# Reordering the start of attention: expert totals and ranks issued earlier on the PE, with matching moves on ScalarE and VectorE

A Trainium2 kernel in raw Bass, reviewed for correctness before it was run.

## The reference

~~~python
import numpy as np
import jax
import jax.numpy as jnp
def _softmax(x, axis=-1):
    return jax.nn.softmax(x, axis=axis)
def _gelu(x):
    return jax.nn.gelu(x, approximate=True)
def _silu(x):
    return jax.nn.silu(x)
def _sigmoid(x):
    return jax.nn.sigmoid(x)
def _layernorm(x, axis=-1, eps=1e-05):
    m = jnp.mean(x, axis=axis, keepdims=True)
    v = jnp.var(x, axis=axis, keepdims=True)
    return (x - m) / jnp.sqrt(v + eps)
def _scatter_add(tgt, idx, src, axis=0):
    return tgt.at[idx].add(src)
def _segment_sum(src, seg, n):
    return jax.ops.segment_sum(src, seg, n)
kernel_name = 'mk_prb_d1_jaxref_r8_b8db9f'
def setup_inputs(seed: int=0):
    np.random.seed(seed)
    _w = jnp.asarray
    def _L0_attn_setup():
        import jax, jax.numpy as jnp
        import numpy as np
        WIDTH = 256
        NUM_HEADS = 16
        HEAD_DIM = WIDTH // NUM_HEADS
        ROPE_DIMS = HEAD_DIM // 2
        WINDOW = 64
        ROPE_BASE = 10000.0
        NEG_INF = -1000000000.0
        def apply_rope(x, dims, offset=0, base=ROPE_BASE):
            L = x.shape[2]
            half = dims // 2
            pos = (offset + jnp.arange(L)).astype(x.dtype)
            inv_freq = jnp.exp(-jnp.log(jnp.asarray(base, x.dtype)) * (jnp.arange(0, dims, 2).astype(x.dtype) / dims))
            theta = pos[:, None] * inv_freq[None, :]
            cos = jnp.cos(theta)[None, None]
            sin = jnp.sin(theta)[None, None]
            x1 = x[..., :half]
            x2 = x[..., half:dims]
            rest = x[..., dims:]
            rx1 = x1 * cos - x2 * sin
            rx2 = x1 * sin + x2 * cos
            return jnp.concatenate([rx1, rx2, rest], axis=-1)
        key = jax.random.key(seed)
        ks = jax.random.split(key, 6)
        B, L, D, hd = (2, 256, WIDTH, HEAD_DIM)
        x = jax.random.normal(ks[0], (B, L, D), dtype=jnp.float32)
        Wq = jax.random.normal(ks[1], (D, D), dtype=jnp.float32) * 0.02
        Wk = jax.random.normal(ks[2], (D, hd), dtype=jnp.float32) * 0.02
        Wv = jax.random.normal(ks[3], (D, hd), dtype=jnp.float32) * 0.02
        Wo = jax.random.normal(ks[4], (D, D), dtype=jnp.float32) * 0.02
        bo = jax.random.normal(ks[5], (D,), dtype=jnp.float32) * 0.02
        return {'x': x, 'Wq': Wq, 'Wk': Wk, 'Wv': Wv, 'Wo': Wo, 'bo': bo}
    _L0_attn_in = _L0_attn_setup()
    def _L0_ffn_setup():
        import jax, jax.numpy as jnp
        import numpy as np
        B, T, D = (2, 128, 256)
        E, F, K = (64, 64, 4)
        S, HS = (2, 64 * 4)
        key = jax.random.key(seed)
        ks = jax.random.split(key, 9)
        s = 0.02
        f32 = jnp.float32
        return {'x': jax.random.normal(ks[0], (B, T, D), f32), 'router_w': jax.random.normal(ks[1], (D, E), f32) * s, 'router_bias': jnp.zeros((E,), f32), 'wg': jax.random.normal(ks[2], (E, D, F), f32) * s, 'wu': jax.random.normal(ks[3], (E, D, F), f32) * s, 'wd': jax.random.normal(ks[4], (E, F, D), f32) * s, 'swg': jax.random.normal(ks[5], (S, D, HS), f32) * s, 'swu': jax.random.normal(ks[6], (S, D, HS), f32) * s, 'swd': jax.random.normal(ks[7], (S, HS, D), f32) * s}
    _L0_ffn_in = _L0_ffn_setup()
    _d = {'L0_attn_x': _L0_attn_in['x'], 'L0_attn_Wq': _L0_attn_in['Wq'], 'L0_attn_Wk': _L0_attn_in['Wk'], 'L0_attn_Wv': _L0_attn_in['Wv'], 'L0_attn_Wo': _L0_attn_in['Wo'], 'L0_attn_bo': _L0_attn_in['bo'], 'L0_ffn_router_w': _L0_ffn_in['router_w'], 'L0_ffn_router_bias': _L0_ffn_in['router_bias'], 'L0_ffn_wg': _L0_ffn_in['wg'], 'L0_ffn_wu': _L0_ffn_in['wu'], 'L0_ffn_wd': _L0_ffn_in['wd'], 'L0_ffn_swg': _L0_ffn_in['swg'], 'L0_ffn_swu': _L0_ffn_in['swu'], 'L0_ffn_swd': _L0_ffn_in['swd']}
    _x0 = _d['L0_attn_x']
    _d['L0_attn_x'] = jax.random.normal(jax.random.fold_in(jax.random.key(seed), 1), (4, 512, 256), dtype=_x0.dtype)
    del _x0
    return _d
def reference(L0_attn_x, L0_attn_Wq, L0_attn_Wk, L0_attn_Wv, L0_attn_Wo, L0_attn_bo, L0_ffn_router_w, L0_ffn_router_bias, L0_ffn_wg, L0_ffn_wu, L0_ffn_wd, L0_ffn_swg, L0_ffn_swu, L0_ffn_swd):
    def _L0_attn_ref(x, Wq, Wk, Wv, Wo, bo):
        import jax, jax.numpy as jnp
        import numpy as np
        WIDTH = 256
        NUM_HEADS = 16
        HEAD_DIM = WIDTH // NUM_HEADS
        ROPE_DIMS = HEAD_DIM // 2
        WINDOW = 64
        ROPE_BASE = 10000.0
        NEG_INF = -1000000000.0
        def apply_rope(x, dims, offset=0, base=ROPE_BASE):
            L = x.shape[2]
            half = dims // 2
            pos = (offset + jnp.arange(L)).astype(x.dtype)
            inv_freq = jnp.exp(-jnp.log(jnp.asarray(base, x.dtype)) * (jnp.arange(0, dims, 2).astype(x.dtype) / dims))
            theta = pos[:, None] * inv_freq[None, :]
            cos = jnp.cos(theta)[None, None]
            sin = jnp.sin(theta)[None, None]
            x1 = x[..., :half]
            x2 = x[..., half:dims]
            rest = x[..., dims:]
            rx1 = x1 * cos - x2 * sin
            rx2 = x1 * sin + x2 * cos
            return jnp.concatenate([rx1, rx2, rest], axis=-1)
        B, L, D = x.shape
        H, hd = (NUM_HEADS, HEAD_DIM)
        scale = hd ** (-0.5)
        q = (x @ Wq).reshape(B, L, H, hd).transpose(0, 2, 1, 3)
        k = (x @ Wk).reshape(B, L, 1, hd).transpose(0, 2, 1, 3)
        v = (x @ Wv).reshape(B, L, 1, hd).transpose(0, 2, 1, 3)
        q = apply_rope(q, ROPE_DIMS)
        k = apply_rope(k, ROPE_DIMS)
        i = jnp.arange(L)[:, None]
        j = jnp.arange(L)[None, :]
        allowed = (i - j >= 0) & (i - j < WINDOW)
        mask = jnp.where(allowed, 0.0, NEG_INF).astype(x.dtype)
        scores = jnp.einsum('bhqd,bkd->bhqk', q, k[:, 0]) * scale
        scores = scores + mask[None, None]
        attn = jax.nn.softmax(scores, axis=-1)
        out = jnp.einsum('bhqk,bkd->bhqd', attn, v[:, 0])
        out = out.transpose(0, 2, 1, 3).reshape(B, L, D)
        return out @ Wo + bo
    def _L0_ffn_ref(x, router_w, router_bias, wg, wu, wd, swg, swu, swd):
        import jax, jax.numpy as jnp
        import numpy as np
        B, T, D = (2, 128, 256)
        E, F, K = (64, 64, 4)
        S, HS = (2, 64 * 4)
        b, t, d = x.shape
        flat = x.reshape(b * t, d)
        n = flat.shape[0]
        logits = flat @ router_w
        scores = jax.nn.softmax(logits, axis=-1)
        _, topk_idx = jax.lax.top_k(logits + router_bias, K)
        topk_scores = jnp.take_along_axis(scores, topk_idx, axis=-1)
        topk_scores = topk_scores / topk_scores.sum(axis=-1, keepdims=True)
        comb = jnp.zeros((n, E), dtype=flat.dtype).at[jnp.arange(n)[:, None], topk_idx].set(topk_scores)
        g = jax.nn.silu(jnp.einsum('nd,edf->nef', flat, wg))
        u = jnp.einsum('nd,edf->nef', flat, wu)
        routed = jnp.einsum('ne,nef,efd->nd', comb, g * u, wd)
        sg = jax.nn.silu(jnp.einsum('nd,sdh->nsh', flat, swg))
        su = jnp.einsum('nd,sdh->nsh', flat, swu)
        shared = jnp.einsum('nsh,shd->nd', sg * su, swd)
        return (routed + shared).reshape(b, t, d)
    x = L0_attn_x
    xn = _layernorm(x, axis=-1)
    x = x + _L0_attn_ref(xn, L0_attn_Wq, L0_attn_Wk, L0_attn_Wv, L0_attn_Wo, L0_attn_bo) + _L0_ffn_ref(xn, L0_ffn_router_w, L0_ffn_router_bias, L0_ffn_wg, L0_ffn_wu, L0_ffn_wd, L0_ffn_swg, L0_ffn_swu, L0_ffn_swd)
    return x
_drawn_inputs = setup_inputs
def setup_inputs(seed=0):
    import zlib
    import numpy as np
    out = dict(_drawn_inputs(seed))
    spreads = {'L0_ffn_router_bias': (0.0, 0.8)}
    factors = {'L0_attn_Wq': 8.0,
     'L0_attn_Wk': 8.0,
     'L0_attn_Wv': 3.671,
     'L0_attn_Wo': 3.648,
     'L0_attn_bo': 45.002,
     'L0_ffn_router_w': 8.0,
     'L0_ffn_wg': 8.0,
     'L0_ffn_wu': 8.0,
     'L0_ffn_wd': 8.0,
     'L0_ffn_swg': 8.0,
     'L0_ffn_swu': 8.0,
     'L0_ffn_swd': 8.0}
    for name, (base, spread) in spreads.items():
        noise = np.random.default_rng([zlib.crc32(name.encode()), seed]).standard_normal(out[name].shape)
        drawn = base * np.exp(spread * noise) if base else spread * noise
        out[name] = jnp.asarray(drawn.astype(out[name].dtype))
    for name, factor in factors.items():
        out[name] = (out[name] * factor).astype(out[name].dtype)
    return out
~~~

## The kernel before

This version passed the check below.

Parts that the change does not touch are left out, as marked.

~~~python
import itertools
from contextlib import ExitStack
import numpy as np
import concourse.bass as bass
from concourse import mybir
B, L, D = 4, 512, 256
H, HD = 16, 16
ROT = HD // 4
WINDOW = 64
ROPE_BASE = 10000.0
MASKED = -1.0e9
E, F, TOPK = 64, 64, 4
S, HS = 2, 256
P = 128
NT = B * L // P
TPB = L // P
NC = D // P
QB = P // WINDOW
NBLK = NT * TOPK + E - 1
GS = 4
NGRP = -(-NBLK // GS)
NQK = (H + 1) * HD
NPROJ = NQK + HD + E
FC = S * HS // P
QPARTS = (0, 0, 0, 1, 1, 2)
KPARTS = (0, 1, 2, 0, 1, 0)
SROWS = len(QPARTS) * HD
MROWS = 2
QROWS = 16
EDGE = QROWS - 1
NQG = P // QROWS
NEAR = WINDOW + EDGE
KROWS = SROWS + MROWS + 2 * EDGE
GT = 4
WE = 2 * NC * F
EPS = 1e-5
CODE = 64.0
LIFT = 2.0 ** 20
ROUND = 1.5 * 2.0 ** 23
BEYOND, TAKEN = 3.0e38, -3.0e38
def layout_constants():
# ... lines 42 to 46 left out
    f32 = {
# ... lines 48 to 50 left out
        "ends": np.tile(P * np.arange(E), (P, 1)),
        "row": P * part[:, None],
    }
    b16 = {
# ... lines 55 to 57 left out
        "ramp": np.tile(np.arange(P), (P, 1)),
# ... lines 59 to 64 left out
    sees = np.tile(sees.reshape(2 * EDGE, 1, QROWS), (1, NQG * H, 1)).reshape(2 * EDGE, NQG * H * QROWS)
# ... lines 66 to 85 left out
SEMAPHORES = (
    "x0 x1 x2 x3 edges picks c32 router wproj c16 bias scattered wsh wshd wo v1_0 v1_1 v1_2 v1_3 placed0 placed1 bo base_stored0 base_stored1 "
    "w0 w1 w2 w3 w4 w5 w6 w7 wdn0 wdn1 wdn2 wdn3 wdn4 wdn5 wdn6 wdn7 acc0 acc1 acc2 acc3 xrow0 xrow1 xrow2 xrow3 xrow4 xrow5 xrow6 xrow7 y0 y1 out "
    "x_T kvr proj q_T k_T by_query max_T by_key weighted o_T a_T shared projected g_T up down "
    "totals ranked expert_row attended "
    "root normed_act xT_out logit proj_q kv_out expo q_part q_out exp aT th gT_out silu y_out "
    "stats moments var scaled rs normed biased route member totals_read rank_read slots rows "
    "q_left diag wslice shifted gate k_out k_near o_out max mpart max_out rden a_tok ah hs h y_out_dve gT_dve expert_read with_x with_bo based sum "
    "v_fill fill prep roped k_split weights down_weights "
# ... lines 95 to 111 left out
def build(nc, x, Wq, Wk, Wv, Wo, bo, router_w, router_bias, wg, wu, wd, swg, swu, swd, c32, c16, edges, w32, w16, out):
    f32, bf16, f16 = mybir.dt.float32, mybir.dt.bfloat16, mybir.dt.float16
    i32, u32 = mybir.dt.int32, mybir.dt.uint32
    ALU, ACT, AX = mybir.AluOpType, mybir.ActivationFunctionType, mybir.AxisListType
    ctx = ExitStack()
    s = {n: ctx.enter_context(nc.semaphore("s_" + n)) for n in SEMAPHORES}
    def sb(name, shape, dt=f32):
        return ctx.enter_context(nc.sbuf_tensor(name, shape, dt))
    def in_steps(v, *dims):
        return bass.AP(v.tensor, v.offset, [list(v.ap[0])] + [list(d) for d in dims])
    psum = ctx.enter_context(nc.psum_tensor("bank", [P, 8 * 512], f32))
# ... lines 123 to 135 left out
    base_d = nc.dram_tensor("base_d", (NT, P, D), f32, kind="Internal").ap()
    xs_d = nc.dram_tensor("xs_d", (NT * P * TOPK, D), f32, kind="Internal").ap()
    y_d = nc.dram_tensor("y_d", (NBLK * P, D), f32, kind="Internal").ap()
# ... lines 139 to 153 left out
    EG = 8
    GW = EG * WE
# ... lines 156 to 161 left out
    VW = 2 * HD
# ... lines 163 to 173 left out
    SCORES_AT = ar.o // D
    NQ = 3
# ... lines 176 to 201 left out
    NX, NW = 8, 4
# ... lines 203 to 207 left out
    OTHER_DOWN = NT * TOPK // GS + 1
# ... lines 209 to 215 left out
    PICKS_AT = NT - 2
    aTb = yb[1][:, 0, :].rearrange("p (c n) -> p c n", c=NC)
    ob = [yb[1][:, 1 + i, :] for i in range(2)]
    XB = NT * TOPK
# ... lines 220 to 222 left out
    GN = GT * P
# ... lines 224 to 226 left out
    LATE_AT = af.o // D + E - 1
    acc = af.take(NT * D).rearrange("p (t d) -> p t d", t=NT)
    ACC_AT = af.o // D + E - 1
# ... lines 230 to 236 left out
    PER_T = QB * 2
    LOADS = {"wproj": 3 * 16, "wsh": 2 * S * 16, "wo": 4 * 16, "w": 2 * NC * 16, "wdn": 2 * 16}
    XT = lambda T: (T + 1) * PER_T
    last_fill = 1 + 2 + 2
    NHID = NT // GT * FC
    def shared_units():
        for i in range(NHID):
            yield "hidden", i
            if FC <= i < NHID - 2:
                yield "project", i - FC
        for T in range(NHID - 2 - FC, NT):
            yield "project", T
    gate_bank = lambda i: bank[(0, 1, 3)[i % 3]]
    up_bank = lambda i: bank[(4, 2, 7)[i % 3]]
    shared_bank = lambda T: bank[5 + T % 2][:, 0:D]
    FETCH_FIRST = 4
    SUM_FIRST = (10, 11, 12)
    FIRST = 10
    route_at = lambda T: 2 if T in (9, 13, 14) else 1
    EXPERT_ROW, EXPONENTS, BIAS_AT = 14, 4, 18
    SCATTERED_AT = lambda T: range(5)
    ROTATED_AT = {3: 8, 5: 10, 7: 12, 9: 14}
    roped_with = lambda T: T + 1 if T < 2 else 2 + T // 2
    NORM = ((0,), (1,), (2,), (3,))
    on_act = lambda T: T % TPB >= TPB // 2
    ready = lambda T: (s["normed_act" if on_act(T) else "normed"], T // TPB * (TPB // 2) + T % (TPB // 2) + 1)
    FIRST_LATE = 8
# ... lines 264 to 266 left out
    KVR = P
    KV_AT = 2
    kvr_of = lambda T: psum[:, KV_AT * 512 + T * KVR:KV_AT * 512 + (T + 1) * KVR]
    kvr_of_tiles = lambda lo, hi: psum[:, KV_AT * 512 + lo * KVR:KV_AT * 512 + hi * KVR].rearrange("p (t n) -> p t n", n=KVR)
    BUSY = 18
# ... lines 272 to 278 left out
    def tensor(pe):
# ... lines 280 to 312 left out
        def busy():
            pe.wait_ge(s["fill"], 1)
            for _ in range(BUSY):
                pe.matmul(bank[4][0:SROWS, 0:5 * SROWS].rearrange("p (t n) -> p t n", n=SROWS), ktok[:, 0, 0:SROWS],
                          ktok[:, 0:5, 0:SROWS], start=True, stop=True)
        def project(T):
            if T == 5:
                kvr_read()
# ... lines 321 to 328 left out
            ins.then_inc(s["proj"], 1)
        def stack(T, i):
            if T == 0 and i == 0:
                pe.wait_ge(s["c16"], 16)
# ... lines 333 to 394 left out
        def last_scores(w):
            T = NT - 1
# ... lines 397 to 445 left out
        def project_out(T):
# ... lines 447 to 453 left out
            wide_reader.append((s["with_x"], T + 1))
        def totals():
            small_free()
            for i in range(2):
                pe.wait_ge(s["member"], i + 1)
                for t in range(8):
                    ins = pe.matmul(small_bank[:, i * E:(i + 1) * E], k16["ones"], member[:, 8 * i + t, :],
                                    start=t == 0, stop=t == 7)
            ins.then_inc(s["totals"], 1)
            small_reader.append((s["totals_read"], 1))
        def rank(i):
            kvr_read()
            pe.wait_ge(s["member"], i + 1)
# ... lines 467 to 491 left out
                                xnT[:, c, g * GN:(g + 1) * GN], start=c == 0, stop=c == NC - 1)
            if half == 1:
                ins.then_inc(s["shared"], 1)
        def shared():
            for kind, i in shared_units():
                if kind == "hidden":
                    if i > 0:
                        hidden(i, 0)
                        hidden(i, 1)
                else:
                    T, t = i, i % GT
                    if T == 0:
                        pe.wait_ge(s["wshd"], 16)
                    if T >= 2:
                        pe.wait_ge(s["based"], T - 1)
                    pe.wait_ge(s["hs"], (T // GT + 1) * FC)
                    for k in range(FC):
                        ins = pe.matmul(shared_bank(T), hs[T // GT % 2][:, k, t * P:(t + 1) * P], wshd[:, k, :], start=k == 0,
                                        stop=k == FC - 1)
                    ins.then_inc(s["projected"], 1)
        def turn(b):
            pe.wait_ge(s[f"xrow{b % NX}"], (b // NX + 1) * 16)
            if b >= 2:
                sem, n = turned(b - 2)
                pe.wait_ge(sem, n)
            elif b == 0:
                pe.wait_ge(s["max"], XT(NT - 1))
            else:
                pe.wait_ge(s["q_out"], 2 * NT)
            o = turn_bank(b)
            for c in range(NC):
                ins = pe.transpose(o[:, c * P:(c + 1) * P], xrow[b % NX][:, c::NC], ident)
            ins.then_inc(s["g_T"], 1)
        def turns(lo, hi):
            for b in range(lo, hi):
                turn(b)
        block_reg = [[ctx.enter_context(pe.register(f"block{n}_{i}")) for i in range(GS)] for n in range(2)]
        def find(G):
            if G == 0:
                pe.wait_ge(s["wslice"], 1)
            pe.load(block_reg[G % 2], wslice[0:1, 2, G * GS:(G + 1) * GS])
        def up(i):
            G, j = divmod(i, GS)
            if i == GS:
                pe.wait_ge(s["exp"], XT(NT - 1))
            if i < XB:
                sem, n = turned(i)
                pe.wait_ge(sem, n)
            pe.wait_ge(s["weights"], i + 1)
            o = pe.snap(block_reg[G % 2][j], min_val=0, max_val=(XB - 1) * D)
            for c in range(NC):
                ins = pe.matmul(up_bank_of(G)[:, j * P:(j + 1) * P], wcur[i % NW][:, c * 2 * F:(c + 1) * 2 * F],
                                x_half[c][:, bass.ds(o, P)], start=c == 0, stop=c == NC - 1)
            ins.then_inc(s["up"], 1)
        def ups(G):
            for i in in_group(G):
                up(i)
        def down(G):
            if G == 0:
                pe.wait_ge(s["o_out"], NT)
                pe.wait_ge(s["exp"], XT(NT - 1))
            if G == 1:
                pe.wait_ge(s["aT"], NT)
                pe.wait_ge(s["with_x"], NT)
            pe.wait_ge(s["h"], G + 1)
            pe.wait_ge(s["down_weights"], in_group(G).stop)
            if G >= 2:
                pe.wait_ge(s["y_out"], 2 * (G - 1))
            for i in in_group(G):
                j = i % GS
                for half, o in enumerate(y_banks(G)):
                    rows64 = slice(half * F, (half + 1) * F)
                    ins = pe.matmul(o[:, j * P:(j + 1) * P], hT[G % 2][rows64, j * P:(j + 1) * P],
                                    down_weights_of(G)[j][rows64, :],
                                    start=True, stop=True)
                    if i == in_group(G).stop - 1:
                        ins.then_inc(s["down"], 1)
        busy()
        for T in range(NT):
            transpose_x(T)
            if T >= 1:
                keys_and_logits(T - 1)
            if T in (2, 4, 6, 8):
                project(T // 2 - 1)
            if T == 12:
                stack(0, 0)
            if T == 13:
                stack_k(0)
            if T == 14:
                stack(0, 1)
        keys_and_logits(NT - 1)
        stack_k(1)
        maxima(0, 0)
        project(4)
        stack(1, 0)
        maxima(0, 1)
        project(5)
        place(0)
        stack(1, 1)
        project(6)
        project(7)
        maxima(1, 0)
        totals()
        for i in range(2):
            rank(i)
        stack_k(2)
        for T in range(1, NT):
            if T > 1:
                maxima(T, 0)
            if T + 1 < NT:
                stack(T + 1, 0)
            if T > 1:
                tokens(T - 2)
            maxima(T, 1)
            scores(T - 1, 0, 0)
            scores(T - 1, 0, 1)
            if T + 1 < NT:
                stack(T + 1, 1)
            if T > 1:
                attention(T - 2)
            scores(T - 1, 1, 0)
            scores(T - 1, 1, 1)
            for t in late_tile(T):
                project(t)
            if T == EXPERT_ROW:
                expert_row()
            place(T)
            if T < NT - 1:
                weigh(T - 1, 0)
            if T + 2 < NT:
                stack_k(T + 2)
            if T < NT - 1:
                weigh(T - 1, 1)
            if 1 < T < NT - 1:
                project_out(T - 2)
        weigh(NT - 2, 0)
        last_scores(0)
        last_maxima(0)
        weigh(NT - 2, 1)
        project_out(NT - 3)
        turns(0, 2)
        last_scores(1)
        last_maxima(1)
        tokens(NT - 2)
        weigh(NT - 1, 0)
        turns(2, 4)
        weigh(NT - 1, 1)
        attention(NT - 2)
        turns(4, 6)
        project_out(NT - 2)
        tokens(NT - 1)
        find(0)
        up(0)
        up(1)
        turns(6, 8)
        up(2)
        up(3)
        find(1)
        attention(NT - 1)
        turns(8, FIRST)
        for G in range(1, NGRP + 1):
            if G == NGRP - 1:
                hidden(0, 0)
                down(G - 1)
            if G < NGRP:
                ups(G)
            if G < NGRP - 1:
                find(G + 1)
            if G == 1:
                project_out(NT - 1)
            for b in turns_of(G)[0]:
                turn(b)
            if G == NGRP:
                hidden(0, 1)
            if G != NGRP - 1:
                down(G - 1)
            for b in turns_of(G)[1]:
                turn(b)
        pe.wait_ge(s["with_x"], NT)
        shared()
    def scalar(act):
        act.dma_start(cf[:, :], c32).then_inc(s["c32"], 16)
        act.dma_start(wproj[:, :, NQK + HD:], rows(router_w)).then_inc(s["router"], 16)
        def root(n):
            ts = slice(NORM[n][0] * TPB, (NORM[n][-1] + 1) * TPB)
            act.wait_ge(s["var"], n + 1)
            act.activation(newt[:, ts], var[:, ts], ACT.Sqrt).then_inc(s["root"], 1)
        def normalize(T):
            b, t = divmod(T, TPB)
            act.wait_ge(s["scaled"], 2 * b + 2)
            act.activation(x_n[b][:, t, :], x_in[b][:, t, :], ACT.Identity, bias=newt[:, T:T + 1],
                           scale=rstd[:, T:T + 1]).then_inc(s["normed_act"], 1)
        def copy_xT(T):
            act.wait_ge(s["x_T"], T + 1)
            act.activation(xnT[:, :, T * P:(T + 1) * P], bank[T % 2][:, 0:D].rearrange("p (c n) -> p c n", c=NC),
                           ACT.Copy).then_inc(s["xT_out"], 1)
        def copy_q(T):
            act.wait_ge(s["proj"], T + 1)
            act.activation(qkv[:, T, 0:H * HD], proj_bank(T)[:, 0:H * HD], ACT.Copy, scale=0.5).then_inc(s["proj_q"], 1)
        def copy_kv(b):
# ... lines 692 to 695 left out
        def copy_logits(i):
            act.wait_ge(s["biased"], i + 1)
            act.activation(logit[:, 8 * i:8 * i + 8, :], kvr_of_tiles(8 * i, 8 * i + 8)[:, :, 2 * HD:2 * HD + E],
                           ACT.Copy).then_inc(s["logit"], 1)
        def cast(T, part):
            q, qt = qk[:, T, 0:H, :], qtok[T % 2]
            n, first = QPARTS.count(part), QPARTS.index(part)
# ... lines 703 to 709 left out
            act.activation(qt[:, :, first:first + n, :], source.unsqueeze(2).to_broadcast([P, H, n, HD]),
                           ACT.Copy).then_inc(s["q_part"], 1)
        def stack(T, i):
            act.wait_ge(s["q_T"], 2 * T + i + 1)
            if T >= NQ and i == 0:
                act.wait_ge(s["by_key"], XT(T - NQ))
            o = stack_bank(T)[:, :].bitcast(bf16).rearrange("p (h n) -> p h n", n=P)
            act.activation(qS[0:SROWS + MROWS, T % NQ, :, 8 * i:8 * i + 8, :].rearrange("p u h q -> p h u q"),
                           o[0:SROWS + MROWS].rearrange("p h (u q) -> p h u q", u=NQG), ACT.Copy).then_inc(s["q_out"], 1)
        def scores(T, w, e):
            n = QB * T + w
            if n >= 2 and e == 0:
                act.wait_ge(s["weighted"], n - 1)
            act.wait_ge(s["by_key"], 2 * n + e + 1)
            act.activation(probs[n % 2][:, e * 512:(e + 1) * 512], bank[2 + e][:, :], ACT.Exp).then_inc(s["exp"], 1)
        def attention(T):
            act.wait_ge(s["a_T"], T + 1)
            if T:
                act.wait_ge(s["attended"], T)
            act.activation(aTb, small_bank[:, 0:D].rearrange("p (c n) -> p c n", c=NC), ACT.Copy).then_inc(s["aT"], 1)
        def exponents():
            act.wait_ge(s["shifted"], 1)
            act.activation(expo, expo, ACT.Exp).then_inc(s["expo"], 1)
        def shared():
            for i in range(NHID):
                act.wait_ge(s["shared"], i + 1)
                if i >= 2:
                    act.wait_ge(s["ah"], i - 1)
                act.activation(th[i % 2], gate_bank(i), ACT.Tanh, scale=0.5).then_inc(s["th"], 1)
        def turn(b):
            if b == 1:
                act.wait_ge(s["q_left"], 2 * NT)
                act.wait_ge(s["weighted"], QB * (NT - 2))
            elif b == FIRST + 1:
                act.wait_ge(s["k_T"], NT)
                act.wait_ge(s["q_T"], 2 * NT)
                act.wait_ge(s["proj"], NT)
                act.wait_ge(s["weighted"], QB * NT)
            elif b in (SCORES_AT, SCORES_AT + 1):
                act.wait_ge(s["by_key"], XT(NT - 1))
                act.wait_ge(s["a_T"], NT)
                act.wait_ge(s["attended"], NT)
            act.wait_ge(s["g_T"], b + 1)
            act.activation(xall[:, b * D:(b + 1) * D], turn_bank(b)[:, 0:D], ACT.Copy).then_inc(s["gT_out"], 1)
        def silu(G):
            n = len(in_group(G)) * P
            act.wait_ge(s["up"], in_group(G).stop)
            if G:
                act.wait_ge(s["h"], G)
            act.activation(sg[0:F, 0:n], up_bank_of(G)[0:F, 0:n], ACT.Silu).then_inc(s["silu"], 1)
        def copy_y(G):
            n = len(in_group(G))
            act.wait_ge(s["down"], 2 * (G + 1))
            if G == 1:
                act.wait_ge(s["base_stored0"], NT // 2 * 16)
                act.wait_ge(s["base_stored1"], NT // 2 * 16)
            if G >= 2:
                act.wait_ge(s[f"y{G % 2}"], G // 2 * 16)
            for half, o in enumerate(y_banks(G)[0:2 if G < NGRP - 2 else 1]):
                act.activation(yb[G % 2][:, 0:n, half * P:(half + 1) * P], o[:, 0:n * P].rearrange("p (j d) -> p j d", d=P),
                               ACT.Copy).then_inc(s["y_out"], 1)
        act.wait_ge(s["v_fill"], 3)
        act.activation(unread[:, :], v1[:, 0, 0:1], ACT.Sqrt)
        root(0)
        normalize(2)
        normalize(3)
        for T in range(NT):
            if T in (5, 9, 13):
                copy_kv(T // TPB - 1)
            if T in (3, 5, 7, 9):
                copy_q(T // 2 - 1)
            copy_xT(T)
            if T == 1:
                root(1)
            if T == 3:
                root(2)
                normalize(6)
                normalize(7)
            if T in (6, 7):
                normalize(T + 4)
            if T == 8:
                root(3)
            if T in (10, 11):
                normalize(T + 4)
            if T == 5:
                cast(0, 0)
            if T == 8:
                cast(0, 1)
            if T == 12:
                cast(1, 0)
            if T == 13:
                stack(0, 0)
            if T == 14:
                cast(1, 1)
            if T == 15:
                stack(0, 1)
        copy_kv(B - 1)
        copy_logits(0)
        copy_logits(1)
        copy_q(4)
        cast(2, 0)
        stack(1, 0)
        cast(2, 1)
        copy_q(5)
        stack(1, 1)
        copy_q(6)
        cast(3, 0)
        copy_q(7)
        act.wait_ge(s["c32"], 16)
        act.activation(unread[:, :], ident[:, 0:1], ACT.Exp)
        for T in range(1, NT):
            if 1 < T < NT - 2:
                cast(T + 2, 0)
            if T + 1 < NT:
                stack(T + 1, 0)
            if T == 1:
                scores(0, 0, 0)
                scores(0, 0, 1)
            if T + 2 < NT:
                cast(T + 2, 1)
            if T > 1:
                scores(T - 1, 0, 0)
                scores(T - 1, 0, 1)
            if T > 1:
                attention(T - 2)
            scores(T - 1, 1, 0)
            scores(T - 1, 1, 1)
            for t in late_tile(T):
                copy_q(t)
            if T + 1 < NT:
                stack(T + 1, 1)
            if T == EXPONENTS:
                exponents()
        scores(NT - 1, 0, 0)
        scores(NT - 1, 0, 1)
        turn(1)
        scores(NT - 1, 1, 0)
        scores(NT - 1, 1, 1)
        turn(3)
        attention(NT - 2)
        turn(5)
        act.activation(unread[:, :], ident[:, 0:1], ACT.Silu)
        turn(7)
        silu(0)
        attention(NT - 1)
        turn(9)
        for G in range(1, NGRP + 1):
            if G == NGRP - 1:
                copy_y(G - 1)
            if G < NGRP:
                silu(G)
            for b in turns_of(G)[0][1:]:
                turn(b)
            if G != NGRP - 1:
                copy_y(G - 1)
            for b in turns_of(G)[1][1:]:
                turn(b)
            if G == NGRP - 1:
                act.activation(unread[:, :], ident[:, 0:1], ACT.Tanh)
        shared()
    def vector(dve):
        rs_n = [0]
        def rs(ins):
            rs_n[0] += 1
            ins.then_inc(s["rs"], 1)
            dve.wait_ge(s["rs"], rs_n[0])
        def statistics(b, tiles):
            dve.wait_ge(s[f"x{b}"], 16)
            for t in tiles:
                dve.bn_stats(stats[:, b % 2 * TPB + t, :], x_in[b][:, t, :]).then_inc(s["stats"], 1)
        def moments(b):
            for t in range(TPB):
                dve.wait_ge(s["stats"], b * TPB + t + 1)
                dve.bn_aggr(mv[:, b * TPB + t, :], stats[:, b % 2 * TPB + t, :]).then_inc(s["moments"], 1)
        def variance(n):
            ts = slice(NORM[n][0] * TPB, (NORM[n][-1] + 1) * TPB)
            dve.wait_ge(s["moments"], ts.stop)
            dve.tensor_scalar(var[:, ts], mv[:, ts, 1], EPS, None, ALU.add).then_inc(s["var"], 1)
        def scale(n):
            ts = slice(NORM[n][0] * TPB, (NORM[n][-1] + 1) * TPB)
            dve.wait_ge(s["root"], n + 1)
            rs(dve.reciprocal(rstd[:, ts], newt[:, ts]))
            rs(dve.tensor_tensor(newt[:, ts], rstd[:, ts], rstd[:, ts], ALU.mult))
            rs(dve.tensor_tensor(newt[:, ts], newt[:, ts], var[:, ts], ALU.mult))
            rs(dve.tensor_scalar(newt[:, ts], newt[:, ts], -0.5, 1.5, ALU.mult, ALU.add))
            dve.tensor_tensor(rstd[:, ts], rstd[:, ts], newt[:, ts], ALU.mult).then_inc(s["scaled"], 1)
            dve.wait_ge(s["scaled"], 2 * n + 1)
            dve.scalar_tensor_tensor(newt[:, ts], mv[:, ts, 0], -1.0, rstd[:, ts], ALU.mult, ALU.mult).then_inc(s["scaled"], 1)
        def normalize(b, n):
            dve.wait_ge(s["scaled"], 2 * n + 1)
            for t in range(TPB // 2):
                T = b * TPB + t
                dve.tensor_scalar(x_n[b][:, t, :], x_in[b][:, t, :], mv[:, T, 0:1], rstd[:, T:T + 1],
                                  ALU.subtract, ALU.mult).then_inc(s["normed"], 1)
        def stack(T):
            dve.wait_ge(s["k_T"], T + 1)
            if T == 0:
                dve.wait_ge(s["fill"], last_fill)
            else:
                dve.wait_ge(s["k_near"], T)
            dve.tensor_copy(kS[0:SROWS + MROWS, T % 2, WINDOW:], small16[0:SROWS + MROWS, 0:P])
            dve.tensor_copy(kS[0:SROWS + MROWS, (T + 1) % 2, 0:WINDOW],
                            small16[0:SROWS + MROWS, P - WINDOW:P]).then_inc(s["k_out"], 1)
        def near(T):
            there = [t for t in range(T) if near_of(t) == near_of(T)]
            if there:
# ... lines 916 to 987 left out
        def chain(ins):
            route_n[0] += 1
            ins.then_inc(s["route"], 1)
            dve.wait_ge(s["route"], route_n[0])
        over_k = lambda v: v.unsqueeze(2).to_broadcast([P, NT, TOPK])
        def routing():
# ... lines 994 to 997 left out
            for i in range(2):
# ... lines 999 to 1014 left out
                yield
            dve.wait_ge(s["totals"], 1)
            dve.tensor_scalar(starts, small_bank[:, 0:2 * E].rearrange("p (i e) -> p i e", i=2), 1.0 / CODE, None,
                              ALU.mult).then_inc(s["totals_read"], 1)
# ... lines 1019 to 1084 left out
            chain(dve.tensor_reduce(emax, gate[:, :, :], AX.X, ALU.add))
            chain(dve.reciprocal(emax, emax))
            dve.tensor_tensor(gate[:, :, :], gate[:, :, :], over_k(emax), ALU.mult).then_inc(s["gate"], 1)
            yield
            dve.wait_ge(s["expert_row"], 1)
            dve.wait_ge(s["diag"], 1)
            dve.tensor_copy(erow, bank[7][:, 0:P]).then_inc(s["expert_read"], 1)
            dve.wait_ge(s["expert_read"], 1)
            chain(dve.tensor_scalar(wslice[0:1, 0, :], erow[0:1, :], float(WE), None, ALU.mult))
            yield
            chain(dve.tensor_scalar(wslice[0:1, 1, :], erow[0:1, :], float(P), None, ALU.mult))
            chain(dve.scalar_tensor_tensor(diag[0:1, :], erow[0:1, :], -1.0, k16["ramp"][0:1, :], ALU.mult, ALU.add))
            chain(dve.tensor_scalar(diag[0:1, :], diag[0:1, :], float(NT * TOPK - 1), None, ALU.min))
            dve.tensor_scalar(wslice[0:1, 2, :], diag[0:1, :], float(D), None, ALU.mult).then_inc(s["wslice"], 1)
        def hidden(G):
            n = len(in_group(G)) * P
            dve.wait_ge(s["silu"], G + 1)
            if G >= 2:
                dve.wait_ge(s["down"], 2 * (G - 1))
            for half in (slice(0, F), slice(F, P)):
                ins = dve.tensor_tensor(hT[G % 2][half, 0:n], up_bank_of(G)[F:P, 0:n], sg[0:F, 0:n], ALU.mult)
            ins.then_inc(s["h"], 1)
        def copy_last_y(G):
            n = len(in_group(G))
            dve.wait_ge(s["down"], 2 * (G + 1))
            dve.wait_ge(s[f"y{G % 2}"], G // 2 * 16)
            dve.tensor_copy(yb[G % 2][:, 0:n, P:2 * P], y_banks(G)[1][:, 0:n * P].rearrange("p (j d) -> p j d", d=P)).then_inc(s["y_out_dve"], 1)
        def shared_hidden(i):
            g, k = divmod(i, FC)
            dve.wait_ge(s["th"], i + 1)
            if i >= 2:
                dve.wait_ge(s["hs"], i - 1)
            dve.scalar_tensor_tensor(ah[i % 2], th[i % 2], 1.0, gate_bank(i), ALU.add, ALU.mult).then_inc(s["ah"], 1)
            dve.wait_ge(s["ah"], i + 1)
            if k == 0 and g >= 2:
                dve.wait_ge(s["projected"], (g - 1) * GT)
            dve.scalar_tensor_tensor(hs[g % 2][:, k, :], ah[i % 2], 0.5, up_bank(i), ALU.mult, ALU.mult).then_inc(s["hs"], 1)
        def add_bias(b):
            dve.wait_ge(s["bo"], 16)
            dve.wait_ge(s[f"acc{b}"], 16)
            a = acc[:, b * TPB:(b + 1) * TPB, :]
            dve.tensor_tensor(a, a, bo_late.unsqueeze(1).to_broadcast([P, TPB, D]), ALU.add).then_inc(s["with_bo"], 1)
        def add_shared(T):
            dve.wait_ge(s["with_bo"], T // TPB + 1)
            if T in SUM_FIRST:
                dve.wait_ge(s["sum"], TOPK * (T + 1))
            dve.wait_ge(s["projected"], T + 1)
            dve.tensor_tensor(acc[:, T, :], acc[:, T, :], shared_bank(T), ALU.add).then_inc(s["based"], 1)
        def sum_up(T):
            a = acc[:, T, :]
            if T in SUM_FIRST:
                dve.wait_ge(s["with_bo"], T // TPB + 1)
            else:
                dve.wait_ge(s["based"], T + 1)
            if T < NT - 1:
                dve.wait_ge(s[f"fetched{T}"], TOPK * 16)
            for k in range(TOPK):
                if T == NT - 1:
                    dve.wait_ge(s[f"last_fetched{k}"], 16)
                if k:
                    dve.wait_ge(s["sum"], TOPK * T + k)
                dve.scalar_tensor_tensor(a, yk[:, T, k, :], gate[:, T, k:k + 1], a, ALU.mult,
                                         ALU.add).then_inc(s["sum"], 1)
        every = range(TPB)
        statistics(0, every)
        moments(0)
        variance(0)
        statistics(1, every[:1])
        scale(0)
        normalize(0, 0)
        statistics(1, every[1:])
        moments(1)
        variance(1)
        statistics(2, every)
        moments(2)
        variance(2)
        scale(1)
        normalize(1, 1)
        scale(2)
        normalize(2, 2)
        statistics(3, every)
        moments(3)
        variance(3)
        leave(0, 0)
        scale(3)
        normalize(3, 3)
        leave(0, 1)
        route = routing()
        next(route)
        leave(1, 0)
        next(route)
        stack(0)
        near(0)
        leave(1, 1)
        next(route)
        stack(1)
        maxima(0, 0)
        maxima(0, 1)
        split(0)
        leave(2, 0)
        next(route)
        place(0)
        near(1)
        leave(2, 1)
        maxima(1, 0)
        next(route)
        next(route)
        for T in range(1, NT):
            if T + 1 < NT:
                stack(T + 1)
            if T > 1:
                maxima(T, 0)
            else:
                next(route)
                next(route)
            if T + 2 < NT:
                leave(T + 2, 0)
            if T > 2:
                add_x(T - 3)
            if T > 1:
                tokens(T - 2)
            maxima(T, 1)
            split(T)
            if T + 2 < NT:
                leave(T + 2, 1)
            place(T)
            if T + 1 < NT:
                near(T + 1)
            for _ in range(route_at(T)):
                next(route, None)
            output(T - 1)
        turn(0)
        add_x(NT - 3)
        tokens(NT - 2)
        turn(2)
        output(NT - 1)
        turn(4)
        add_x(NT - 2)
        tokens(NT - 1)
        turn(6)
        hidden(0)
        turn(8)
        for G in range(1, NGRP + 1):
            if G == 1:
                add_x(NT - 1)
            for b in turns_of(G)[0][:1]:
                turn(b)
            if G == NGRP - 1:
                copy_last_y(G - 1)
            if G < NGRP:
                hidden(G)
            for b in turns_of(G)[1][:1]:
                turn(b)
            if NGRP - B <= G < NGRP:
                add_bias(G - (NGRP - B))
        copy_last_y(NGRP - 1)
        for i in range(NHID - 2):
            shared_hidden(i)
            if i >= FC:
                add_shared(i - FC)
                sum_up(i - FC)
        shared_hidden(NHID - 2)
        sum_up(10)
        shared_hidden(NHID - 1)
        sum_up(11)
        add_shared(10)
        add_shared(11)
        sum_up(12)
        add_shared(12)
        add_shared(13)
        sum_up(13)
        add_shared(14)
        add_shared(15)
        sum_up(14)
        sum_up(15)
    def gpsimd(pool):
        pool.memset(v0[:, :, HD:], 0.5).then_inc(s["v_fill"], 1)
        pool.memset(v1[:, :, :], 0.5).then_inc(s["v_fill"], 1)
        pool.wait_ge(s["v_fill"], 2)
        pool.memset(v1[0:WINDOW, :, 0:HD], 0.0).then_inc(s["v_fill"], 1)
        pool.memset(ktok[:, :, :], 1.0).then_inc(s["fill"], 1)
        for r in qrow:
            pool.memset(r[:, :, SROWS:], 0.0).then_inc(s["fill"], 1)
        pool.memset(kS[:, :, :], 0.0).then_inc(s["fill"], 1)
        pool.memset(kN[0:SROWS + MROWS], 0.0).then_inc(s["fill"], 1)
        pool.wait_ge(s["fill"], last_fill)
        prep_n = [0]
        def prep(ins):
            prep_n[0] += 1
            ins.then_inc(s["prep"], 1)
            pool.wait_ge(s["prep"], prep_n[0])
        def prepare_k(b):
            ts = slice(b * TPB, (b + 1) * TPB)
            pool.wait_ge(s["kv_out"], b + 1)
            k = qk[:, ts, H, :]
            x1, x2 = k[:, :, 0:ROT], k[:, :, ROT:2 * ROT]
            cs, sn = [k32[n].rearrange("p (t d) -> p t d", d=2 * ROT)[:, :, 0:ROT] for n in ("cos", "sin")]
            pool.tensor_tensor(krope[0], x1, cs, ALU.mult)
            pool.tensor_tensor(krope[1], x2, sn, ALU.mult)
            pool.tensor_tensor(krope[2], x1, sn, ALU.mult)
            prep(pool.tensor_tensor(krope[3], x2, cs, ALU.mult))
            pool.tensor_tensor(x1, krope[0], krope[1], ALU.subtract)
# ... lines 1287 to 1374 left out
        for T in range(1, NT):
            if T in ROTATED_AT:
                pieces = rotate(ROTATED_AT[T], ROTATED_AT[T] + 2)
            for i in SCATTERED_AT(T):
# ... lines 1379 to 1382 left out
                else:
                    pool.wait_ge(s["weighted"], QB * (T - 1) + i - 2)
                next(slots, None)
                if i % 2:
                    next(pieces, None)
        for _ in slots:
            pass
# ... lines 1390 to 1412 left out
    def sync(sp):
# ... lines 1414 to 1490 left out
        DOWN_AT, NEXT_DOWN_AT = 7, 13
        for T in range(NT):
            if T == NT - 1:
                load_blocks(0, NX)
                sp.wait_ge(s["with_x"], 3 * TPB)
                last_group = load_experts((EG - 1,))
                next(last_group)
                next(last_group)
            else:
                place(T)
# ... lines 1501 to 1511 left out
            if DOWN_AT <= T < DOWN_AT + 3:
                next(first_down)
                next(first_down)
            for _ in range(2 if T < NT - 1 else 0):
                next(loads, None)
            if T == PICKS_AT:
                sp.wait_ge(s["by_key"], XT(NT - TPB))
# ... lines 1519 to 1529 left out
        for b in (14, 16):
            next(loads)
            next(loads)
            load_blocks(b, b + 2)
        def store_y(G):
# ... lines 1535 to 1557 left out
        for G in range(1, NGRP + 1):
# ... lines 1559 to 1564 left out
            if G < 3:
                next(last_group)
            if G == BIAS_AT:
                sp.wait_ge(s["g_T"], XB)
                sp.dma_start(bo_late, bo.partition_broadcast(P)).then_inc(s["bo"], 16)
            store_y(G - 1)
            for i in range(GS * G, GS * (G + 1)):
                if i > LATE_AT + 2 and i % 2:
                    next(late, None)
                if i > ACC_AT + 2 and i % 4 == 0:
                    next(base, None)
        for _ in late:
            pass
# ... lines 1578 to 1588 left out
_INS = ["x", "Wq", "Wk", "Wv", "Wo", "bo", "router_w", "router_bias", "wg", "wu", "wd", "swg", "swu", "swd"]
def kernel(**inputs):
# ... lines 1591 to 1597 left out
    args = [nc.dram_tensor(n, a.shape, mybir.dt.from_np(a.dtype), kind="ExternalInput").ap() for n, a in arrays.items()]
    out = nc.dram_tensor("out_0", (B, L, D), mybir.dt.float32, kind="ExternalOutput").ap()
# ... lines 1600 to 1603 left out
~~~

## The change

The change brings the expert-routing work forward so that it overlaps the first attention tile. On the PE, `totals()` and both `rank(i)` calls move up among `maxima(0, 1)` and `place(0)`, with `project(5)` and `stack(1, 1)` ahead of them. VectorE runs its fourth routing step before `maxima(0, 0)`, and `stack(1)` and `near(1)` move behind the fifth. ScalarE reorders its casts and copies to follow the PE. No arithmetic changes.

~~~diff
--- before.py
+++ after.py
@@ -583,18 +583,18 @@
         stack_k(1)
         maxima(0, 0)
         project(4)
         stack(1, 0)
+        project(5)
+        stack(1, 1)
+        totals()
         maxima(0, 1)
-        project(5)
+        rank(0)
         place(0)
-        stack(1, 1)
+        rank(1)
         project(6)
         project(7)
         maxima(1, 0)
-        totals()
-        for i in range(2):
-            rank(i)
         stack_k(2)
         for T in range(1, NT):
             if T > 1:
                 maxima(T, 0)
@@ -808,13 +808,13 @@
         copy_logits(1)
         copy_q(4)
         cast(2, 0)
         stack(1, 0)
-        cast(2, 1)
         copy_q(5)
         stack(1, 1)
+        cast(2, 1)
+        cast(3, 0)
         copy_q(6)
-        cast(3, 0)
         copy_q(7)
         act.wait_ge(s["c32"], 16)
         act.activation(unread[:, :], ident[:, 0:1], ACT.Exp)
         for T in range(1, NT):
@@ -1176,20 +1176,20 @@
         stack(0)
         near(0)
         leave(1, 1)
         next(route)
-        stack(1)
+        next(route)
         maxima(0, 0)
         maxima(0, 1)
         split(0)
         leave(2, 0)
         next(route)
+        stack(1)
+        near(1)
         place(0)
-        near(1)
+        next(route)
         leave(2, 1)
         maxima(1, 0)
-        next(route)
-        next(route)
         for T in range(1, NT):
             if T + 1 < NT:
                 stack(T + 1)
             if T > 1:
~~~

## The check

The check is the build for the chip, then a run in the instruction-level simulator with its race detector on. The run must end, and the outputs must be finite and agree with the reference within bounds. The ways it can end:

A. it passes
B. a data race: two accesses to the same memory (SBUF, PSUM or DRAM) that nothing orders, a PSUM bank conflict among them
C. a semaphore race: a wait that different increments can meet, or an increment or clear that is not ordered with a wait and can change what the wait sees
D. deadlock or hang: instructions wait on each other for ever, whether the build finds the cycle, the simulator stops, or the run times out
E. NaN or inf turns up in an output or on the way
F. wrong values: finite, but they differ from the reference by more than the check allows
G. a read of memory that was never written or still holds another tile's data, or an access out of bounds
H. the build refuses the kernel: no space, an operand or instruction that the hardware rules do not allow, or a check of the builder such as low-precision accumulation
I. the chip stops the program with an error

## The review, before the run

Only issue order changes, so the risk lies in waits between in-order engines and in shared PSUM banks.

**1. The small bank: `stack_k(1)`, `totals()`, DVE `stack(1)` (least trusted).**
- On the PE, `stack_k(1)` still precedes `maxima(0, 0)`. Its result is what DVE `stack(1)` reads: `small16[0:SROWS + MROWS, 0:P]`, after `k_T` >= 2. That read raises `k_out` to 2.
- `totals()` begins with `small_free()` and writes `small_bank[:, i * E:(i + 1) * E]`, fp32 columns 0–127. By its name `small16` is the bf16 view of that bank, so its columns 0–127 are fp32 columns 0–63, which `totals()` overwrites.
- `small_free()` must therefore hold the PE until DVE `stack(1)` has read the keys. The `small_reader` list exists for this; `totals()` appends its own reader to it. The body of `stack_k` is not shown, but its entry should be `k_out` >= 2.
- Previously DVE `stack(1)` ran before `maxima(0, 0)`, and PE `maxima(1, 0)`, which needs those keys, came before `totals()`. The wait was always met.
- Now DVE runs `maxima(0, 1)`, `split(0)`, `leave(2, 0)`, `next(route)`, and only then `stack(1)`.

**2. Which routing step waits for totals.** `routing()` has a `yield` at the end of each pass of `for i in range(2)`. The step after the loop opens with `dve.wait_ge(s["totals"], 1)`.
- One yield per pass would put that wait in step 3. The old order would then have hung, because old step 3 preceded `stack(1)` while PE `totals()` followed `maxima(1, 0)`.
- Two yields per pass fit. Step 4 ends with `member` at 2, and step 5 waits for totals. The old step 5 sat just after `maxima(1, 0)`, matching the old PE order.
- With two yields, the new fifth `next(route)` waits for `totals` >= 1. PE `totals()` waits for `k_out` >= 2, and the DVE instruction that supplies it is queued behind that wait. Neither engine can move.
- Three yields per pass would normally put `member` = 2 in step 6. PE `totals()` needs `member` >= 2 and now precedes PE `maxima(0, 1)`. DVE `maxima(0, 1)` needs that PE work and precedes step 6. That is also a cycle.
- Escape needs `member` = 2 by step 4 with the totals wait in step 6 or later, or a `stack_k` that shares nothing with `small_bank`. Neither looks likely from the visible code.

**3. Routing step count.** Six `next(route)` calls precede the T loop both before and after. Steps in the loop, including `route_at`, are unmoved.

**4. ScalarE order.** `copy_q(4)`, `stack(1,0)`, `copy_q(5)`, `stack(1,1)`, `copy_q(6)`, `copy_q(7)` follow the PE's `project`/`stack` order. `cast(3, 0)` now runs before `copy_q(6)`. It refills `qtok[1]`, whose reader `stack(1, 1)` is earlier on the PE. Tile 3's q was copied in the T = 9 trip, so its rope does not depend on the moved copies. No cycle found.

**5. `project(5)` and the kvr banks.** `if T == 5: kvr_read()` remains. ScalarE issues `copy_kv(B - 1)` and both `copy_logits` before `copy_q(4)`, so that wait can be met.

**6. Ranks against projections.** `rank(0)` and `rank(1)` now precede `project(6)` and `project(7)`. The ranks use space released by `kvr_read`, and the bank choices of both are hidden. If they share a bank without a `rank_read` wait, that is a race. The suspected hang comes first.

**7. kS reuse.** `near(1)` still follows `stack(1)`, and `stack(2)` still follows both. `stack(1)` waits for `k_near` >= 1 from `near(0)`, which is earlier. Safe.

**8. Values.** Shapes, dtypes, fills and accumulation flags are untouched. If the run ends, the numbers should match.

Chances: A 0.15, B 0.05, C 0.02, D 0.74, E 0.01, F 0.01, G 0.01, H 0.01, I 0.00.

Forecast: D.

## The result

The version deadlocked.

~~~text
DeadlockException: Deadlock detected!
simulate(): machine quiescent with 18 timeline(s) still parked — deadlock:
  core 0 I-4959: parked on SemWait { wait: SyncWait { sync_type: semaphore, id: 203, ant_name: Some("s_q_left"), wait_mode: sem_ge_imm, wait_value: Some(5), wait_reg: None }, receive_overhead_ns: 8 }
  core 0 I-4961: parked on DeviceAcquire { device: Engine { engine: Activation, component: WAIT_STAGE }, role: OTHER, parts: DeviceParts { mask: 65535, mode: 0 } }
  core 0 I-5862: parked on SemWait { wait: SyncWait { sync_type: semaphore, id: 160, ant_name: Some("s_by_query"), wait_mode: sem_ge_imm, wait_value: Some(3), wait_reg: None }, receive_overhead_ns: 7 }
  core 0 I-5864: parked on DeviceAcquire { device: Engine { engine: DVE, component: WAIT_STAGE }, role: OTHER, parts: DeviceParts { mask: 65535, mode: 0 } }
  core 0 I-5866: parked on DeviceAcquire { device: Engine { engine: DVE, component: WAIT_STAGE }, role: OTHER, parts: DeviceParts { mask: 65535, mode: 0 } }
  core 0 I-5868: parked on DeviceAcquire { device: Engine { engine: DVE, component: WAIT_STAGE }, role: OTHER, parts: DeviceParts { mask: 65535, mode: 0 } }
  core 0 I-5870: parked on DeviceAcquire { device: Engine { engine: DVE, component: WAIT_STAGE }, role: OTHER, parts: DeviceParts { mask: 65535, mode: 0 } }
  core 0 I-5872: parked on DeviceAcquire { device: Engine { engine: DVE, component: WAIT_STAGE }, role: OTHER, parts: DeviceParts { mask: 65535, mode: 0 } }
  core 0 I-5874: parked on DeviceAcquire { device: Engine { engine: DVE, component: WAIT_STAGE }, role: OTHER, parts: DeviceParts { mask: 65535, mode: 0 } }
  core 0 I-5875: parked on DeviceAcquire { device: Engine { engine: DVE, component: WAIT_STAGE }, role: OTHER, parts: DeviceParts { mask: 65535, mode: 0 } }
  core 0 I-5877: parked on DeviceAcquire { device: Engine { engine: DVE, component: WAIT_STAGE }, role: OTHER, parts: DeviceParts { mask: 65535, mode: 0 } }
  core 0 I-5885: parked on DeviceAcquire { device: Engine { engine: DVE, component: ISSUE_QUEUE }, role: OTHER, parts: DeviceParts { mask: 65535, mode: 0 } }
  core 0 I-687: parked on SemWait { wait: SyncWait { sync_type: semaphore, id: 208, ant_name: Some("s_k_out"), wait_mode: sem_ge_imm, wait_value: Some(2), wait_reg: None }, receive_overhead_ns: 12 }
  core 0 I-7205: parked on SemWait { wait: SyncWait { sync_type: semaphore, id: 179, ant_name: Some("s_proj_q"), wait_mode: sem_ge_imm, wait_value: Some(8), wait_reg: None }, receive_overhead_ns: 8 }
  core 0 I-81: parked on SemWait { wa
~~~

## The repair

A later version passed the same check. Against the failing version:

~~~diff
--- before.py
+++ after.py
@@ -1172,24 +1172,24 @@
         route = routing()
         next(route)
         leave(1, 0)
         next(route)
         stack(0)
         near(0)
         leave(1, 1)
         next(route)
         next(route)
+        stack(1)
         maxima(0, 0)
         maxima(0, 1)
         split(0)
         leave(2, 0)
         next(route)
-        stack(1)
         near(1)
         place(0)
         next(route)
         leave(2, 1)
         maxima(1, 0)
         for T in range(1, NT):
             if T + 1 < NT:
                 stack(T + 1)
             if T > 1:
~~~

## Which parts matter

Each of these was run through the same check:

- only the part of the repair at lines 1181 to 1181 (from `maxima(0, 0)`) of the failing version: failed with a data race ("PsumBankConflict: PSUM bank conflict (core 0): DVE READ(bank) and the earlier PE WRITE(bank) both use PSUM bank 6, partitions 0-31, and nothing orders them: the earlier instruction is PE instruction #170 and engine DVE is only synchronized with PE instructions through #160. Two engines may not access one 2048-byte PSUM bank within the same 32-partition quadrant at the same time, reads included and whether or not their bytes overlap (here partitions 0-31 on PE and 0-97 on DVE): the bank is one single-ported RAM per partition and the hardware does not arbi")
- only the part of the repair at lines 1186 to 1186 (from `stack(1)`) of the failing version: deadlocked, as before

## Why

The change moved two things past each other on two in-order engines. On the PE, `totals()` now comes before `maxima(0, 1)`. On VectorE, `stack(1)` now comes after `maxima(0, 1)`.

The order on the PE in the failing version is: `stack_k(1)`, `maxima(0, 0)`, `project(4)`, `stack(1, 0)`, `project(5)`, `stack(1, 1)`, `totals()`, `maxima(0, 1)`. `totals()` opens with `small_free()`, which waits for the last reader of the small bank. After `stack_k(1)` that reader is VectorE `stack(1)`, whose second copy carries `.then_inc(s["k_out"], 1)`. `stack(0)` has brought `k_out` to 1, so `stack(1)` must bring it to 2. The tool shows I-687 parked on `s_k_out` with `wait_value: Some(2)`.

The order on VectorE is: `stack(0)`, `near(0)`, `leave(1, 1)`, two `next(route)`, `maxima(0, 0)`, `maxima(0, 1)`, `split(0)`, `leave(2, 0)`, `next(route)`, `stack(1)`. `PER_T = QB * 2` is 4, which gives each of the two `maxima` calls of tile 0 two counts; the bodies of `maxima` are left out, so this is inferred. Counts 1 and 2 belong to `maxima(0, 0)`, and count 3 is the first of `maxima(0, 1)`. I-5862 is parked on `s_by_query` with `Some(3)`.

The cycle follows:
- The PE, at `totals()`, waits for VectorE `stack(1)`, which stands behind VectorE `maxima(0, 1)`.
- VectorE, at `maxima(0, 1)`, waits for PE `maxima(0, 1)`, which stands behind `totals()`.

The other waits printed are consequences. `s_q_left` >= 5 is the fifth `leave`, `leave(2, 0)`, which stands behind VectorE `maxima(0, 1)`. `s_proj_q` >= 8 is `copy_q(7)` on ScalarE, late in a ScalarE queue that is itself stuck.

The repair moves VectorE `stack(1)` ahead of `maxima(0, 0)`. All it needs comes earlier: `k_T` >= 2 from `stack_k(1)`, which precedes PE `maxima(0, 0)`, and `k_near` >= 1 from `near(0)`. `k_out` then reaches 2 before VectorE can block on `by_query` 3, so `totals()` proceeds. This is a cure: the order changes, and no wait is dropped.

The runs of parts show that the two hunks form one move. The hunk at 1186 alone removes the only `stack(1)` before the tile loop, and it still deadlocks. The hunk at 1181 alone calls `stack(1)` twice, and it ends in a bank 6 conflict instead. That program matches the full repair until the extra call, which stands after VectorE `maxima(0, 1)`, so the cycle was broken there.

The extra call could cause that race in at least two ways. Its own read may be unordered: partitions 0-97 match `SROWS + MROWS` = 98 rows. Or its extra `k_out` count may release a later PE write one stack early. The message does not say which.

The ScalarE moves, the early PE `totals()` and `rank`, the routing steps, and the places of `near(1)` and `place(0)` all stand in the passing version. None of them had to be undone once `stack(1)` was moved; they were not run one by one.

The tool does not name the engine of I-687, and the bodies of `small_free` and `stack_k` are left out. That the wait sits in `totals()` is inferred. Any PE wait on `k_out` >= 2 ahead of `maxima(0, 1)` gives the same cycle.

## On a chip

It would hang on a chip too: each engine runs its own in-order stream and both waits can never be met, so the run would end in an execution timeout. This rests on the Trainium skill's "Debugging Trainium Hangs", which lists an unsatisfiable set of semaphore waits as a cause of hangs, and on the code order; it was not run on a chip.

## The review in hindsight

The forecast of D was right, and so was half of the cycle. The deciding step was "`small_free()` must therefore hold the PE until DVE `stack(1)` has read the keys", set beside VectorE running `maxima(0, 1)` before `stack(1)`. The tool confirms the wait on `k_out` >= 2.

The other half rested on a step that the run did not reach: "the new fifth `next(route)` waits for `totals` >= 1". VectorE never got that far; it stopped at `maxima(0, 1)` on `by_query` >= 3. The review made the outcome depend on how many yields the routing loop has, but with the `small_free()` step the printed call lists were enough. PE `totals()` stands before PE `maxima(0, 1)`, and VectorE `maxima(0, 1)` stands before `stack(1)`. The review used that very link, "DVE `maxima(0, 1)` needs that PE work", but only in its three-yield branch and for `member`.

The first of its two escapes was therefore false: a later wait for totals would not have saved the kernel. The passing version also shows that the three-yield case, with `member` at 2 in step 6, does not apply: it keeps `totals()` ahead of PE `maxima(0, 1)`, with four routing steps before VectorE `maxima(0, 1)`.

## What to carry to other kernels

When a call moves earlier on one engine and another moves later on a second engine, write both call lists side by side. For every wait at the moved call, find where the increment stands in the other list and what it must pass first. A bank that several stages share adds a wait for its last reader, so moving that reader later holds back the next writer and everything queued behind it. Moving a call takes both the insertion and the removal: here the insertion alone left the call doubled and ended in a PSUM bank conflict, and the removal alone still deadlocked.
